# A change to a kernel

A Trainium2 kernel in raw Bass. Each change is traced through the code before it is run; then its result is given, and at the end why.

## The inputs

From the reference program:

~~~python
kernel_name = 'mk_gnn_preln_d4_gnn_r16_2e2a41'
~~~

The reference program's inputs, by name, type and shape:

~~~text
x: float32 [625, 768]
src: int32 [10000]
dst: int32 [10000]
edge_type_3: int32 [10000]
node_type_3: int32 [625]
L0_gnn_W1: float32 [768, 2048]
L0_gnn_a1_src: float32 [4, 512]
L0_gnn_a1_dst: float32 [4, 512]
L0_gnn_b1: float32 [2048]
L0_gnn_W2: float32 [2048, 768]
L0_gnn_a2_src: float32 [1, 768]
L0_gnn_a2_dst: float32 [1, 768]
L0_gnn_b2: float32 [768]
L1_gnn_W1: float32 [768, 2048]
L1_gnn_att_src1: float32 [4, 512]
L1_gnn_att_dst1: float32 [4, 512]
L1_gnn_b1: float32 [2048]
L1_gnn_W2: float32 [2048, 768]
L1_gnn_att_src2: float32 [1, 768]
L1_gnn_att_dst2: float32 [1, 768]
L1_gnn_b2: float32 [768]
L2_gnn_node_emb: float32 [3, 128]
L2_gnn_w_rel1: float32 [3, 896, 896]
L2_gnn_w_root1: float32 [896, 896]
L2_gnn_b1: float32 [896]
L2_gnn_w_rel2: float32 [3, 896, 768]
L2_gnn_w_root2: float32 [896, 768]
L2_gnn_b2: float32 [768]
L2_gnn_w_rel3: float32 [3, 768, 768]
L2_gnn_w_root3: float32 [768, 768]
L2_gnn_b3: float32 [768]
L3_gnn_W1: float32 [768, 768]
L3_gnn_a_src1: float32 [8, 96]
L3_gnn_a_dst1: float32 [8, 96]
L3_gnn_b1: float32 [768]
L3_gnn_W2: float32 [768, 768]
L3_gnn_a_src2: float32 [1, 768]
L3_gnn_a_dst2: float32 [1, 768]
L3_gnn_b2: float32 [768]
~~~

## The kernel

This version passes the check below. Parts that the changes do not touch are left out, as marked.

~~~python
import numpy as np
import concourse.bass as bass
from concourse import mybir
from contextlib import ExitStack
F32, F32R, F16, BF16 = mybir.dt.float32, mybir.dt.float32r, mybir.dt.float16, mybir.dt.bfloat16
U16, I32 = mybir.dt.uint16, mybir.dt.int32
ALU, ACT, AX = mybir.AluOpType, mybir.ActivationFunctionType, mybir.AxisListType
N, D, E, R, TD = 625, 768, 10000, 3, 128
NT = 5
P = N // NT
NP = 628
HC = NP // 2
ET = E // P
EG = 1
NG = ET // EG
SLOTS = 7
MOST = -(-ET // SLOTS)
ETP = SLOTS * MOST
LOADED = 5
BACK = 3
KW = 125
NW = R * N // KW
NB = 18
SP2 = N + 1
DOTS = 2 * NT
BANK = 512
BANKS = 8
STAGED, SPLIT = 3 * 384, 5 * 384
LOADS = 4
WMAX = 384
SLOPE, EPS, ABSENT, FLOOR = 0.2, 1e-5, -1e37, -1e30
PASSES = ((0, 0), (0, 1), (1, 0))
EARLY_K = 4
FIRST_MATRIX = {1: ("project", 1, 0, 256), 2: ("relation", 1, 0, 0, 384), 3: ("project", 3, 0, 384)}
EXACT = 4096.0
CLONES = 2
BY_ROWS = 4
GAT_HEADS = {0: (4, 512), 1: (4, 512), 3: (8, 96)}
RGCN_IN = {1: 7, 2: 7, 3: 6}
RGCN_CHUNKS = {1: ((0, 384), (384, 256), (640, 256)), 2: ((0, 384), (384, 384)), 3: ((0, 384), (384, 384))}
AGAIN_AFTER = {(0, 1): (0, 1), (0, 2): (2, 3), (1, 0): (4,)}
SCRATCH = 512
class Signals:
    def __init__(self, sems, known):
        self.sems, self.known, self.counts, self.seen = sems, known, dict.fromkeys(sems, 0), {}
    def up(self, name, *key, by=1):
        self.counts[name] += by
        self.seen[key] = (name, self.counts[name])
        return self.sems[name], by
    def same(self, key, *other):
        self.seen[other] = self.seen[key]
    def at(self, *key):
        name, value = self.known.get(key, (next(iter(self.sems)), 1))
        return self.sems[name], value
def groups(w):
    return ((0, 4, 256), (4, 1, 256)) if w <= 256 else ((0, 2, BANK), (2, 2, BANK), (4, 1, BANK))
def tick(l, h, t, lag=3):
    if t == 0:
        yield ("mask_rows", l, h, 0)
    if 0 <= t < NT:
        yield ("score_rows", l, h, t)
    if t + 1 < NT:
        yield ("mask_rows", l, h, t + 1)
    if 1 <= t <= NT:
        yield ("softmax", l, h, t - 1)
    if lag <= t < NT + lag:
        yield ("attention_T", l, h, t - lag)
def normalized(l, d):
    yield ("norm_T", l, d)
    yield ("norm_in", l, d)
def rows_of(s):
    yield ("rows", s)
    yield ("rows_lo", s)
    yield ("dots", s, 0, DOTS)
def wide_heads(l):
    heads = 4
    def chunk(h, i):
        return ("project", l, 2 * h + i, 256)
    def scored(h, d):
        yield ("mask_rows", l, h, d)
        yield ("score_rows", l, h, d)
        if d:
            yield ("softmax", l, h, d - 1)
    if l == 0:
        tiles = [(i, k) for i in range(2) for k in range(6)]
        def k_tile():
            i, k = tiles.pop(0)
            yield ("part", chunk(0, i), k, k + 1)
            yield ("split", chunk(0, i), k + 1)
            if k == 5:
                yield ("rows", chunk(0, i))
# ... lines 92 to 202 left out
            yield ("split", second, 10)
            yield ("part", second, 10, 12)
            yield ("split", second, 12)
def gat_steps(l):
    heads, dh = GAT_HEADS[l]
    if l == 3:
        yield ("project", l, 0, 384)
        yield from rows_of(("project", l, 0, 384))
        yield ("part", ("project", l, 1, 384), 0, 2)
        yield from (("score_sum", l, 0), ("spread", l, 0), ("scores", l, 0), ("mask_rows", l, 0, 0))
        yield ("project", l, 1, 384)
        yield ("split", ("project", l, 1, 384), 1)
        for t in range(heads * NT + 3):
            h, d = t // NT, t % NT
            if h > 1 and d == 2:
                yield ("elu_sum", l, h - 2, 0)
            if h < heads:
                yield ("score_rows", l, h, d)
                if d == 1 and h + 1 < heads:
                    yield ("score_sum", l, h + 1)
                if d == NT - 1 and h + 1 < heads:
                    yield ("scores", l, h + 1)
            if t + 1 < heads * NT:
                yield ("mask_rows", l, (t + 1) // NT, (t + 1) % NT)
            if 0 < t <= heads * NT:
                yield ("softmax", l, (t - 1) // NT, (t - 1) % NT)
            if t == 2:
                yield from rows_of(("project", l, 1, 384))
            if t >= 3:
                yield ("attention_T", l, (t - 3) // NT, (t - 3) % NT)
            if h > 1 and d == 2:
                yield ("elu_high", l, h - 2, 0)
            if d == 2 and h + 1 < heads:
                yield ("spread", l, h + 1)
            if h and d == 4:
                yield ("aggregate", l, h - 1, 0)
            if h > 1 and d == 0:
                yield ("aggregate_rest", l, h - 2, 0)
            if h > 1 and d == 1:
                yield ("elu", l, h - 2, 0)
        h = heads - 1
# ... lines 244 to 250 left out
    last = ("project2", l, 2, 256)
# ... lines 252 to 343 left out
    def begin(s, tiles):
        if s in FIRST_MATRIX.values():
            out["early", s] = tiles[:EARLY_K]
    for l, (heads, dh) in GAT_HEADS.items():
# ... lines 348 to 378 left out
def build(nc, I, out, known):
    ctx = ExitStack()
    with ctx:
        STEPS = list(steps())
# ... lines 383 to 393 left out
        def ring(columns):
            wide = next(first_tile[s] for s in STEPS if s[0] == "relation")
            at_col, before = [], []
            for n in range(len(W)):
                size = 256 if n < wide else WMAX
                i = (n if n < wide else n - wide) % (columns // size)
                at_col.append(i * size)
                over = [m for m in range(max(0, n - 16), n)
                        if at_col[m] < i * size + size and i * size < at_col[m] + (256 if m < wide else WMAX)]
                before.append(over[-1] if over else None)
            return at_col, before
        stage_col, stage_before = ring(STAGED)
        pair_col, pair_before = ring(SPLIT)
        def staged(n):
            _, rows, w = W[n]
            return stage[:rows, stage_col[n]:stage_col[n] + w]
        def pair(n, part, w=None):
            _, rows, width = W[n]
            return pairs[:rows, part, pair_col[n]:pair_col[n] + (w or width)]
# ... lines 413 to 431 left out
                 "norm_scale", "input_hi", "input_lo", "scores_step", "score_rows",
                 "leaky_rows", "masked", "exp_ready", "prob_step", "prob_ready", "x_bias", "att_hi",
                 "att_lo", "elu_step", "elu_exp", "x2_hi", "x2_lo", "dve_step", "count_step",
                 "bounds_step", "bounds", "count_rows", "edge_sums", "graph", "pool_const", "pool_step",
                 "x_added", "embed", "embed_hi", "mean_step", "log_counts", "log_mask",
                 "repeats", "repeat_step", "clones", "degree_rows", "stage_root", "stage_step"]
        names += [f"onehot{i}" for i in range(SLOTS)] + [f"onehot_used{i}" for i in range(SLOTS)]
        names += [f"x_first{d}" for d in range(NT)]
        dmas = ([f"weight_in{i}" for i in range(LOADS)] + [f"x_in{i}" for i in range(2)]
                + [f"x_out{i}" for i in range(2)] + [f"att_vec{i}" for i in range(2)]
                + ["edges_in", "bias_in", "bias2_in", "small_in", "counts_out0", "counts_out1", "graph_out0",
                   "graph_out1", "graph_in", "degrees_out", "degrees_in"]
                + [f"counts_back{d}" for d in range(NT)] + [f"counts_in{d}" for d in range(NT)] + [f"x2_moved{h}" for h in range(GAT_HEADS[3][0])])
        sems = {n: ctx.enter_context(nc.semaphore(n)) for n in names + dmas}
        G = Signals(sems, known)
        up, at = G.up, G.at
        base = -(-nc.sbuf_base // 32) * 32
        def sb(name, shape, dt, off):
            off = -(-off // 32) * 32
            return nc.alloc_sbuf_tensor_at(name, shape, dt, offset=base + off)
        tile_b = 2 * NP * 4
        XB = sb("XB", [128, 7, 2, NP], F32R, 0)
        o1 = 7 * tile_b
        XA = sb("XA", [128, 9, 2, NP], F32R, o1)
        og = o1 + 9 * tile_b
        def sg(name, shape, dt, size):
            nonlocal og
            t = sb(name, shape, dt, og)
            og += -(-size // 32) * 32
            return t
        Hg = sg("Hg", [P, NT, 2, 1024], F32R, NT * 2 * 1024 * 4)
        AT = sg("AT", [P, NT, 2, NP], F32R, NT * 2 * NP * 4)
# ... lines 464 to 484 left out
        MT = sb("MT", [128, R, NT, NP], F32R, ol); ol += R * NT * NP * 4
# ... lines 486 to 489 left out
        def sl(name, shape, dt, size):
            nonlocal ol
            t = sb(name, shape, dt, ol)
            ol += -(-size // 32) * 32
            return t
# ... lines 495 to 501 left out
        def sc(name, shape, dt, size):
            nonlocal oc
            t = sb(name, shape, dt, oc)
            oc += -(-size // 32) * 32
            return t
        CW = R * N + 1
# ... lines 508 to 547 left out
        oa = -(-max(og, ol) // 32) * 32
        def sa(name, shape, dt, size):
            nonlocal oa
            t = sb(name, shape, dt, oa)
            oa += -(-size // 32) * 32
            return t
        stage = sa("stage", [128, STAGED], F32, STAGED * 4)
        pairs = sa("pairs", [128, 2, SPLIT], F32R, 2 * SPLIT * 4)
        ort = oa
        mn = sa("mn", [128, 2, NP], F32, 2 * NP * 4)
        rl = sa("rl", [128, 2, NP], F32, 2 * NP * 4)
        oa += NP * 4
        xl = sb("xl", [P, 2, D], F32, ort)
        xo = sb("xo", [P, 2, D], F32, ort + 2 * D * 4)
        assert 4 * D * 4 <= 5 * NP * 4
        hn = sa("hn", [P, D], F32, D * 4)
        ident = sa("ident", [128, 128], F32, 512)
        b1t = sa("b1t", [128, 16], F32, 64)
        bns = sa("bns", [P, 2, 2, 6], F32, 96)
        mv = sa("mv", [P, 2, 2], F32, 16)
        ve = sa("ve", [P, 2, 1], F32, 8)
        rstd = sa("rstd", [P, 2, 1], F32, 8)
        nb = sa("nb", [P, 2, 1], F32, 8)
        mhalf = sa("mhalf", [P, 1], F32, 4)
        inv = sa("inv", [P, NT, R], F32, 60)
        pickc = sa("pickc", [P, NT, CLONES], F32, 4 * NT * CLONES)
        pick_id = sa("pick_id", [128, CLONES], F32, 4 * CLONES)
        once = sa("once", [128, 1], F32, 4)
        xc = sa("xc", [128, 6 * CLONES], F32, 24 * CLONES)
        most = sa("most", [128, 2], F32, 8)
# ... lines 578 to 589 left out
        assert base + oa <= nc.sbuf_usable_end, (base + oa, nc.sbuf_usable_end)
        x_scr = nc.dram_tensor("x_scratch", [3, N, D], F32).ap()
        cr_scr = nc.dram_tensor("relation_counts", [N * R, N], U16).ap()
        deg_scr = nc.dram_tensor("relation_degrees", [N * R], F32).ap()
        cn_scr = nc.dram_tensor("edge_counts", [N, NP], U16).ap()
        ps = ctx.enter_context(nc.psum_tensor("ps", [128, BANKS * BANK], F32))
        fill_of, place, user = {}, [], {}
        def slot(q):
            s0 = place[q] * BANK
            return ps[:, s0:min(s0 + 2 * BANK, BANKS * BANK)]
        def halves(q, rows, n=HC):
            return slot(q).rearrange("p (c n) -> p c n", c=2)[:rows, :, :n]
        def pitched(q):
            return slot(q)[:P, :NT * 128].rearrange("p (j c) -> p j c", j=NT)[:, :, :P]
        def h2(ap):
            return ap.rearrange("p (c n) -> p c n", c=2)
        def source(s):
            if s[0] == "project":
                return [(XB, k, 128) for k in range(6)]
            if s[0] == "project2":
                if s[1] == 3:
                    return [(XA, k, 128) for k in range(6)]
                return [(XA, k, 128) if k < 9 else (XB, k - 9, 128) for k in range(16)]
            return [((XB if s[1] == 2 else XA), k, 128) for k in range(RGCN_IN[s[1]])]
        def source_ready(s, k):
            if s[0] == "project":
                return ("input lo", s[1], NT - 1)
            if s[0] == "project2":
                return ("x2 moved", (128 * k + 127) // 96) if s[1] == 3 else ("x2 lo", s[1], k // 4, k % 4)
            if s[1] == 1:
                return ("embed lo",) if k == 6 else ("input lo", 2, NT - 1)
            c = next(c for c, (f0, w) in enumerate(RGCN_CHUNKS[s[1] - 1]) if f0 <= 128 * k < f0 + w)
            return ("stage lo", s[1] - 1, c, k - RGCN_CHUNKS[s[1] - 1][c][0] // 128)
        def row_dest(s, s0, n, part, w):
            if s[0] == "project":
                c0 = s[2] * w % 1024
                return Hg[:, s0:s0 + n, part, c0:c0 + w]
            if s[0] == "project2":
                return Hg[:, s0:s0 + n, part, s[2] * w:s[2] * w + w]
            return Hl[:rows_in(s, s0), s0:s0 + n, s[3], part, :w]
        def copied(s):
            return s[0] == "project" and s[-1] == 256
        def psum_rows(q, n, pitch, w, rows=P):
            return slot(q)[:rows, :n * pitch].rearrange("p (n c) -> p n c", n=n)[:, :, :w]
        def rows_in(s, t):
            return P + CLONES if s[0] == "relation" and t == NT - 1 else P
        def att_of(l, h):
            return XB if l == 3 and h % 2 else AT
        gat_projects = [s[1] for s in STEPS if s[0] == "rows" and s[1][0] in ("project", "project2")]
        narrow_projects = [s for s in gat_projects if s[0] == "project" and s[-1] == 256]
        def pieces(s):
            if s[0] == "project" and s[1] == 3:
                return [(4 * s[2] + i, 96 * i, 96) for i in range(4)]
            return [(s[2] if s[0] == "project2" else s[2] % 2, 0, s[3])]
        def last_piece(s):
            _, l, h = s
            heads = GAT_HEADS[l][0]
            if h == heads:
                return ("project2", l, 2, 256)
            return ("project", l, 2 * h + 1, 256) if l < 3 else ("project", l, h // 4, 384)
# ... lines 650 to 664 left out
        def agg_key(l, h, f):
            return (l, h, f) if l < 3 else (l, h)
        def x2_place(l, h, f):
            if l == 3:
                return XA, 6 + h % 3
            i = 4 * h + f
            return (XA, i) if i < 9 else (XB, i - 9)
        block = ctx.enter_context(nc.Block())
        @block.tensor
        def _(pe):
# ... lines 675 to 677 left out
            def acquire(*key, banks=2):
                q = len(place)
                fill_of[key] = q
                start = end[0]
                while start + banks > BANKS or held & set(range(start, start + banks)):
                    start = start + 1 if start < BANKS else 0
                end[0] = start + banks
                place.append(start)
                mine = range(start, start + banks)
                for last_user in sorted({user[b] for b in mine if b in user}):
                    pe.wait_ge(*at("free", last_user))
                for b in mine:
                    user[b] = q
                return q
            pe.wait_ge(*at("ident",))
            for s in STEPS:
                kind = s[0]
                if kind in ("project", "project2", "relation", "part", "early", "late"):
# ... lines 696 to 709 left out
                    for k0 in range(k_from, k_to or len(src), 2):
                        block_k = range(k0, min(k0 + 2, k_to or len(src)))
                        for g in mine:
# ... lines 713 to 717 left out
                            for k in block_k:
# ... lines 719 to 722 left out
                                if g == mine[0]:
# ... lines 724 to 726 left out
                                    if ready != waited:
# ... lines 728 to 730 left out
                                        pe.wait_ge(*at(*waited))
                                    pe.wait_ge(*at("weights lo", n))
                                for t in range(ns):
                                    m = rows_in(s, s0 + t)
# ... lines 735 to 742 left out
                            if block_k[-1] == len(src) - 1:
                                last.then_inc(*up("psum_filled", "filled", "rows", s, g))
                        if block_k[-1] == len(src) - 1:
                            G.same(("filled", "rows", s, len(gs) - 1), "weights used", n)
                        elif kind != "early":
                            last.then_inc(*up("weights_used", "weights used", n))
                    if by_rows:
                        block_k = range(len(src) - BY_ROWS, len(src))
                        for g, (s0, ns, pitch) in enumerate(gs):
                            for t in range(ns):
                                for k in block_k:
                                    X, xi, rows = src[k]
                                    n = first_tile[s] + k
                                    if s0 + t == 0:
                                        pe.wait_ge(*at(*source_ready(s, k)))
                                        pe.wait_ge(*at("weights lo", n))
                                    for i, (a, b) in enumerate(PASSES):
                                        last = mm(slot(qs[g])[:P, t * pitch:t * pitch + w],
                                                  X[:rows, xi, a, P * (s0 + t):P * (s0 + t) + P], pair(n, b),
                                                  start=False, stop=k == block_k[-1] and i == 2, skip_group_check=True)
                                    if s0 + t == NT - 1 and k < block_k[-1]:
                                        last.then_inc(*up("weights_used", "weights used", n))
                                last.then_inc(*up("psum_filled", "row filled", s, s0 + t))
                            G.same(("row filled", s, s0 + ns - 1), "filled", "rows", s, g)
                        G.same(("row filled", s, NT - 1), "weights used", n)
# ... lines 768 to 771 left out
                elif kind == "spread":
                    q = acquire(*s)
                    pe.wait_ge(*at("scores col", *s[1:]))
                    hb = heads_order[s[1:]] % 2
                    for j in range(NT):
                        last = nc.tensor.transpose(slot(q)[:P, 128 * j:128 * j + P],
                                                   asad[:, hb, 0, j:j + 1].to_broadcast([P, P]), ident[:P, :P])
                    last.then_inc(*up("psum_filled", "filled", *s))
                elif kind in ("attention_T", "mean_T"):
                    M = prob if kind == "attention_T" else mean
                    d = s[-1]
                    q = acquire(*s)
                    pe.wait_ge(*at("rows ready", *s))
                    for j in range(NT):
                        m = P + CLONES if kind == "mean_T" and j == NT - 1 else P
                        last = nc.tensor.transpose(slot(q)[:m, 128 * j:128 * j + P], M[:, d, P * j:P * j + m],
                                                   ident[:P, :P])
                    last.then_inc(*up("psum_filled", "filled", *s))
                elif kind == "degrees":
                    q = acquire(*s)
                    pe.wait_ge(*at("inverse degrees"))
                    for j in range(NT):
                        last = nc.tensor.transpose(slot(q)[:, 128 * j:128 * j + P],
                                                   inv[:, j, s[1]:s[1] + 1].to_broadcast([P, 128]), ident[:P, :P])
                    last.then_inc(*up("psum_filled", "filled", *s))
                elif kind == "repeats":
                    q = acquire(*s)
                    pe.wait_ge(*at("ones"))
                    for d in range(NT):
                        pe.wait_ge(*at("repeats in", d))
                        for c in range(2):
                            last = mm(halves(q, 128)[:, c, :], ones16[:, :], repeats[:, d, HC * c:HC * c + HC],
                                      start=d == 0, stop=d == NT - 1)
                    last.then_inc(*up("psum_filled", "filled", *s))
                elif kind in ("aggregate", "aggregate_rest"):
                    _, l, h, f = s
# ... lines 808 to 812 left out
                    for c in ((0, 1) if l < 3 else (0,) if first_half else (1,)):
                        if f == 0:
                            pe.wait_ge(*at("att lo", l, h, 2 + 2 * c))
                        for t in range(NT):
                            for i, (a, b) in enumerate(PASSES):
# ... lines 818 to 820 left out
                    if l < 3 or not first_half:
                        last.then_inc(*up("psum_filled", "filled", *key))
                elif kind == "output":
                    _, l, d = s
                    q = acquire(*s)
                    pe.wait_ge(*at("att lo", l, GAT_HEADS[l][0], d))
                    for c in range(2):
                        for t in range(NT):
# ... lines 829 to 832 left out
                        if c == 0 and (l, d) == (3, NT - 1):
                            last.then_inc(*up("psum_filled", "filled first half", *s))
                    last.then_inc(*up("psum_filled", "filled", *s))
                elif kind == "norm_T":
                    q = acquire(*s)
                    pe.wait_ge(*at("norm rows", *s[1:]))
                    rows = hn if s[1] else h_first[:, s[2]]
                    for k in range(6):
# ... lines 841 to 970 left out
                        last.then_inc(*up("psum_filled", "filled", "combine_tile", c, d, r))
# ... lines 972 to 976 left out
            def load_weights(upto):
                while loaded[0] < min(upto, len(W)):
                    n = loaded[0]
                    ap = W[n][0]
                    if stage_before[n] is not None:
                        sp.wait_ge(*at("weights lo", stage_before[n]))
                    sp.dma_start(staged(n), ap).then_inc(
                        *up(f"weight_in{n % LOADS}", "weights in", n, by=16))
                    loaded[0] += 1
# ... lines 986 to 1045 left out
            def split_lo(upto):
                while split[0] < min(upto, len(W)):
                    n = split[0]
                    pool.wait_ge(*at("weights hi", n))
                    nc.gpsimd.tensor_tensor(pair(n, 1), staged(n), pair(n, 0).bitcast(F32), ALU.subtract).then_inc(
                        *up("weights_lo", "weights lo", n))
                    split[0] += 1
# ... lines 1053 to 1080 left out
            def log_mask(again, d, whole, b):
                pool.wait_ge(*at("log counts", again, d))
                nc.gpsimd.tensor_tensor(lnc[:, d, :N], lnc[:, d, :N], whole[:, b, :N], ALU.add).then_inc(
                    *up("log_mask", "mask", again, d))
# ... lines 1085 to 1120 left out
        def _(act):
            A = nc.scalar.activation
            split = [0]
            def split_hi(upto):
                while split[0] < min(upto, len(W)):
                    n = split[0]
                    act.wait_ge(*at("weights in", n))
                    if pair_before[n] is not None:
                        act.wait_ge(*at("weights used", pair_before[n]))
                    A(pair(n, 0), staged(n), ACT.Copy).then_inc(
                        *up("weights_hi", "weights hi", n))
                    split[0] += 1
# ... lines 1133 to 1149 left out
            def load_vectors(i):
                s = gat_projects[i]
                if i >= 2:
                    act.wait_ge(*at("vectors read", i - 2))
                w = s[3]
                for v, name in enumerate(("a1", "a2")[s[0] == "project2"] + x for x in ("src", "dst")):
                    src = I[f"{name}_{s[1]}"][s[2] * w:s[2] * w + w]
                    act.dma_start(ab[:, i % 2, v, :w], src.partition_broadcast(P)).then_inc(
                        *up(f"att_vec{i % 2}", "vectors in", i, v, by=16))
            def store_x(i, ap, dst):
                act.dma_start(dst, ap).then_inc(*up(f"x_out{i % 2}", "x stored", i, by=16))
            def norm_rows(n, x_ap):
                b = n % 2
                act.wait_ge(*at("norm shift", n))
                l, d = norm_list[n]
                if l:
                    act.wait_ge(*at("filled", "norm_T", *norm_list[n - 1]))
                A(hn[:, :] if l else h_first[:, d], x_ap, ACT.Relu, bias=nb[:, b, :], scale=rstd[:, b, :]).then_inc(
                    *up("norm_rows", "norm rows", *norm_list[n]))
            def row_hi(s, w):
                for g, (s0, ns, pitch) in enumerate(groups(w)):
# ... lines 1171 to 1173 left out
                    q = fill_of["rows", s, g]
                    A(row_dest(s, s0, ns, 0, w), psum_rows(q, ns, pitch, w, rows_in(s, s0)), ACT.Copy).then_inc(
                        *up("hi_ready", "rows hi", s, g))
                    if copied(s):
# ... lines 1178 to 1180 left out
                        if s[1] and s[2] == g == 0:
                            act.wait_ge(*at("x and bias", xr["output", s[1] - 1, NT - 1]))
                        A(full[:, s0:s0 + ns, :], psum_rows(q, ns, pitch, w), ACT.Copy).then_inc(
                            *up("hi_ready", "rows full", s, g))
                        G.same(("rows full", s, g), "free", q)
            def log_self(d):
                b, wb = d % 2, 1 - d % 2
                act.wait_ge(*at("edge counts", d))
                if d >= 2:
                    act.wait_ge(*at("mask", False, d - 2))
                A(cw[:, wb, :N], cn[:, b, :N], ACT.Ln, bias=tiny[:, :]).then_inc(
                    *up("log_counts", "log edges", d))
                act.wait_ge(*at("self loops", d))
                act.wait_ge(*at("log edges", d))
                A(cw[:, wb, P * d:P * d + P], diag[:, b, :], ACT.Ln, bias=tiny[:, :]).then_inc(
                    *up("log_counts", "log counts", False, d))
            def log_counts(again, d, whole):
                act.wait_ge(*at("at least one", again, d))
                A(whole[:, d % 2, :N], whole[:, d % 2, :N], ACT.Ln).then_inc(
                    *up("log_counts", "log counts", again, d))
            def transposed_hi(s, dest, name):
                d = s[-1]
                act.wait_ge(*at("filled", *s))
                A(dest[:P, 0:NT, 0, P * d:P * d + P], pitched(fill_of[s]), ACT.Copy).then_inc(
                    *up("att_hi", name + " hi", *s[1:]))
            act.dma_start(b1t[:, :16], I["b1_0"]).then_inc(*up("bias_in", "b1 in", 0, by=16))
            for d in range(NT):
                act.dma_start(x_first[:, d], I["x"][P * d:P * d + P, :]).then_inc(
                    *up(f"x_first{d}", "x in", d, by=16))
            for s in STEPS:
                kind = s[0]
                split_hi(split_limit(s))
                if kind == "load_x":
                    i = xr[s]
                    norm_rows(s[1], x_first[:, s[1]])
                    G.same(("norm rows", 0, s[1]), "x read", i)
                    if s[1] == NT - 1:
                        load_vectors(0)
# ... lines 1219 to 1229 left out
                elif kind == "norm_in":
                    l, d = s[1:]
                    q = fill_of["norm_T", l, d]
                    X = XA if l == 2 else XB
                    act.wait_ge(*at("filled", "norm_T", l, d))
                    A(X[:, 0:6, 0, P * d:P * d + P].rearrange("p (b k) c -> p b k c", b=2),
                      halves(q, 128, 3 * P).rearrange("p b (k c) -> p b k c", k=3), ACT.Copy).then_inc(
                        *up("input_hi", "input hi", l, d))
                elif kind == "rows":
# ... lines 1239 to 1241 left out
                    if kind != "relation":
# ... lines 1243 to 1245 left out
                        if kind == "project2" and s[2] == 0 and s[1] < 3:
                            act.wait_ge(*at("elu sum", agg_order[s[1], GAT_HEADS[s[1]][0] - 1, 3]))
                            bias = I[f"b1_{s[1] + 1}"]
                            act.dma_start(b1t[:, :bias.shape[1]], bias).then_inc(
                                *up("bias_in", "b1 in", s[1] + 1, by=16))
                elif kind == "scores":
# ... lines 1252 to 1257 left out
                    for i, scale in enumerate((1.0, SLOPE)):
                        A(asb[:, i, :N].rearrange("p (j c) -> p j c", j=NT), pitched(fill_of["spread", l, h]), ACT.Copy,
                          scale=scale).then_inc(*up("score_rows", "scores", n, i))
                    G.same(("scores", n, 1), "score rows", l, h)
                    G.same(("scores", n, 1), "free", fill_of["spread", l, h])
# ... lines 1263 to 1275 left out
                elif kind == "attention_T":
                    l, h, d = s[1:]
                    if d == 0:
                        if l == 3 and h < 2:
                            act.wait_ge(*at("filled", "rows", ("project", 3, 1, 384), 2))
                        elif l == 3:
                            act.wait_ge(*at("filled", "aggregate", l, h - 2, 0))
                        elif h or l:
                            prev = ("aggregate", l, h - 1, 3) if h else ("output", 0, NT - 1)
                            act.wait_ge(*at("filled", *prev))
                    transposed_hi(s, att_of(l, h), "att")
                    if (l, h, d) == (1, 4, NT - 1):
                        act.dma_start(nti[:, :], I["node_type"].partition_broadcast(R)).then_inc(
                            *up("small_in", "types in", by=16))
                        act.dma_start(emf[:, :], I["emb"]).then_inc(*up("small_in", "emb in", by=16))
                elif kind == "mean_T":
                    r, d = s[1:]
                    q = fill_of[s]
                    act.wait_ge(*at("filled", *s))
                    if (r, d) == (0, 0):
                        act.wait_ge(*at("MT pad"))
                    A(MT[:P, r, 0:NT - 1, P * d:P * d + P], pitched(q)[:, 0:NT - 1], ACT.Copy)
                    A(MT[:P + CLONES, r, NT - 1, P * d:P * d + P],
                      slot(q)[:P + CLONES, 128 * (NT - 1):128 * (NT - 1) + P], ACT.Copy).then_inc(
                        *up("att_hi", "mean hi", r, d))
                    G.same(("mean hi", r, d), "free", q)
                elif kind == "degrees":
                    act.wait_ge(*at("filled", *s))
                    A(degrees[:, s[1], :N].rearrange("p (j c) -> p j c", j=NT),
                      slot(fill_of[s])[:, :NT * 128].rearrange("p (j c) -> p j c", j=NT)[:, :, :P],
                      ACT.Copy).then_inc(*up("degree_rows", "degree rows", s[1]))
                    G.same(("degree rows", s[1]), "free", fill_of[s])
                elif kind == "elu":
# ... lines 1309 to 1313 left out
                    act.wait_ge(*at("b1 in", l))
                    act.wait_ge(*at("filled", "aggregate", *s[1:]))
                    if n >= 2:
                        act.wait_ge(*at("elu sum", n - 2))
                    if (h, f) == (0, 0) and l:
                        for b in range(2):
# ... lines 1320 to 1323 left out
                elif kind == "elu_high":
                    l, h, f = s[1:]
                    n = agg_order[s[1:]]
                    m = 128 if l < 3 else 96
                    act.wait_ge(*at("elu sum", n))
                    if l == 3 and h >= 3:
                        act.wait_ge(*at("x2 moved", h - 3))
                    X, xi = x2_place(l, h, f)
                    A(X[:m, xi, 0, :], rl[:m, n % 2, :], ACT.Copy).then_inc(*up("x2_hi", "x2 hi", n))
                elif kind == "output":
                    l, d = s[1:]
# ... lines 1335 to 1408 left out
        def _(dve):
            V = nc.vector
            last_tile = None
            junks, picks_done = [0], [0]
            def stats(n, x_ap):
                b = n % 2
                if n >= 2:
                    dve.wait_ge(*at("norm scale", n - 2))
                for i in range(2):
                    V.bn_stats(bns[:, b, i, :], x_ap[:, 384 * i:384 * i + 384]).then_inc(
                        *up("dve_step", "half stats", n, i))
                dve.wait_ge(*at("half stats", n, 1))
                V.bn_aggr(mv[:, b, :], bns[:, b, :, :].rearrange("p a c -> p (a c)")).then_inc(
                    *up("norm_stats", "norm stats", n))
            bound_steps = iter(range(50))
            def step(instruction):
                key = ("bounds step", next(bound_steps))
                instruction.then_inc(*up("bounds_step", *key))
                dve.wait_ge(*at(*key))
            def minus_hi(out_ap, whole, hi_ap):
                return V.tensor_tensor(out_ap, whole, hi_ap.bitcast(F32), ALU.subtract)
            def finish_tile():
                nonlocal last_tile
                if last_tile is not None:
                    X, xi, m, b, hi, lo = last_tile
                    dve.wait_ge(*at(*hi))
                    if lo[0] == "stage lo":
                        V.scalar_tensor_tensor(out=X[:, xi, 1, :], in0=rl[:, b, :], scalar=0.0,
                                               in1=X[:, xi, 0, :].bitcast(F32), op0=ALU.max,
                                               op1=ALU.subtract).then_inc(*up("x2_lo", *lo))
                    else:
                        minus_hi(X[:m, xi, 1, :], rl[:m, b, :], X[:m, xi, 0, :]).then_inc(*up("x2_lo", *lo))
                last_tile = None
            def transposed_lo(s, dest, name):
                d = s[-1]
                dve.wait_ge(*at(name + " hi", *s[1:]))
                c = slice(P * d, P * d + P)
                minus_hi(dest[:P, 0:NT, 1, c], pitched(fill_of[s]), dest[:P, 0:NT, 0, c]).then_inc(
                    *up("att_lo", name + " lo", *s[1:]))
                G.same((name + " lo", *s[1:]), "free", fill_of[s])
            def sum_relations(d):
# ... lines 1450 to 1454 left out
                T = V.tensor_tensor
# ... lines 1456 to 1466 left out
            def pick_columns(out_of, rows, n, picked=picked):
                for j in range(CLONES):
                    k = picks_done[0]
                    picks_done[0] += 1
                    if k >= 2:
                        dve.wait_ge(*at("pick", k - 2))
                    V.tensor_tensor_reduce(out=picked[:n, k % 2, :N], in0=rows, in1=pick[:n, j, :N], scale=1.0,
                                           scalar=0.0, op0=ALU.mult, op1=ALU.add, accum_out=out_of(j)).then_inc(
                        *up("stage_step", "pick", k))
                return "pick", picks_done[0] - 1
# ... lines 1477 to 1501 left out
            def score_pads(again):
                V.memset(asb[:, :, N:NP], 0.0).then_inc(*up("graph", "score pad", again))
                V.memset(lnc[:, :, N:NP], FLOOR).then_inc(*up("graph", "mask pad", again))
                dve.wait_ge(*at("mask pad", again))
            def mask_again(d):
                if d == 0:
                    dve.wait_ge(*at("stage lo", 2, 1, 2))
                    score_pads(True)
                    dve.wait_ge(*at("graph in"))
                counts = cg_four[:, d, :N] if d < NT - 1 else cg_last[:, :N]
                V.tensor_scalar(lnc[:, d, :N], counts, 0.0, ABSENT, ALU.is_equal, ALU.mult).then_inc(
                    *up("graph", "absent", True, d))
                if d >= 2:
                    dve.wait_ge(*at("mask", True, d - 2))
                V.tensor_scalar(cw_again[:, d % 2, :N], counts, 1.0, None, ALU.max).then_inc(
                    *up("graph", "at least one", True, d))
            V.memset(cn[:, :, N:NP], 0).then_inc(*up("graph", "cn pad"))
            V.memset(repeats[:, :, N:NP], 0.0)
            V.memset(tiny[:, :], -1.0 / FLOOR)
            V.memset(ones16[:, :], 1.0).then_inc(*up("repeats", "ones"))
            V.memset(AT[:, :, :, N:NP].bitcast(F32), 0.0).then_inc(*up("graph", "AT pad"))
            score_pads(False)
            for s in STEPS:
                kind = s[0]
                if kind not in ("mask_rows", "score_rows", "softmax", "attention_T", "aggregate", "elu", "elu_high", "combine", "relation_sum", "part",
                                "split", "early", "late", "spread", "split_to", "norm_T") or (kind == "attention_T" and s[1] < 3):
                    finish_tile()
                if kind == "load_x":
                    i = xr[s]
                    dve.wait_ge(*at("x in", i))
                    stats(s[1], x_first[:, s[1]])
                elif kind == "norm_in":
                    l, d = s[1:]
                    q = fill_of["norm_T", l, d]
                    X = XA if l == 2 else XB
                    dve.wait_ge(*at("input hi", l, d))
                    c = slice(P * d, P * d + P)
                    if l == 2:
# ... lines 1540 to 1551 left out
                    if l == 2 and d == NT - 1:
                        whole = xc[:, :].rearrange("p (k j) -> p k j", j=CLONES)
                        dve.wait_ge(*at("clone rows", d))
                        V.tensor_copy(XA[:, 0:6, 0, N:N + CLONES], whole).then_inc(*up("repeat_step", "clone hi"))
                        dve.wait_ge(*at("clone hi"))
                        minus_hi(XA[:, 0:6, 1, N:N + CLONES], whole, XA[:, 0:6, 0, N:N + CLONES]).then_inc(
                            *up("clones", "clones in"))
# ... lines 1559 to 1660 left out
                    def note(instruction):
                        key = ("repeat", next(n))
                        instruction.then_inc(*up("repeat_step", *key))
                        dve.wait_ge(*at(*key))
# ... lines 1665 to 1762 left out
                elif kind == "mask_rows":
# ... lines 1764 to 1767 left out
                    if n >= NT:
                        dve.wait_ge(*at("filled", "attention_T", *list(soft_order)[n - NT]))
                    if h == 0:
                        dve.wait_ge(*at("mask", l == 3, d))
# ... lines 1772 to 1775 left out
                    l, h, d = s[1:]
                    n = soft_order[s[1:]]
                    dve.wait_ge(*at("leaky rows", n))
                    V.tensor_tensor_reduce(out=prob[:, d, :N + 1], in0=prob[:, d, :N + 1], in1=lnc[:, d, :N + 1],
                                           scale=-1.0, scalar=-FLOOR, op0=ALU.add, op1=ALU.min,
                                           accum_out=mx[:, d:d + 1]).then_inc(*up("masked", "masked", n))
                elif kind == "softmax":
                    l, h, d = s[1:]
                    n = soft_order[s[1:]]
                    dve.wait_ge(*at("exp", n))
                    V.reciprocal(rden[:, d:d + 1], den[:, d:d + 1]).then_inc(*up("prob_step", "rden", n))
                elif kind == "attention_T":
                    transposed_lo(s, att_of(*s[1:3]), "att")
                elif kind == "elu":
                    l, h, f = s[1:]
                    n = agg_order[s[1:]]
                    m = 128 if l < 3 else 96
                    q = fill_of[("aggregate", *s[1:])]
                    bcol = 4 * h + f if l < 3 else h
                    dve.wait_ge(*at("elu exp", n))
                    V.tensor_scalar(mn[:m, n % 2, :], mn[:m, n % 2, :], 1.0, -1.0, ALU.min, ALU.add).then_inc(
                        *up("elu_step", "elu min", n))
                elif kind == "elu_sum":
                    l, h, f = s[1:]
                    n = agg_order[s[1:]]
# ... lines 1801 to 1803 left out
                    dve.wait_ge(*at("b1 in", l))
                    dve.wait_ge(*at("elu min", n))
                    V.scalar_tensor_tensor(out=h2(rl[:m, n % 2, :]), in0=halves(q, m), scalar=b1t[:m, bcol:bcol + 1],
                                           in1=h2(mn[:m, n % 2, :]), op0=ALU.add, op1=ALU.max).then_inc(
# ... lines 1808 to 1810 left out
                elif kind == "output":
# ... lines 1812 to 1820 left out
                    if d == 0:
                        dve.wait_ge(*at("masked", soft_order[l, GAT_HEADS[l][0], NT - 1]))
                    if (l, d) == (3, NT - 1):
                        for c in range(2):
# ... lines 1825 to 1923 left out
                        dve.wait_ge(*at("filled", "combine_tile", c, d, r))
# ... lines 1925 to 1943 left out
                    dve.wait_ge(*at("filled", "combine_tile", 1, NT - 1, R - 1))
# ... lines 1945 to 1947 left out
def describe(nc, inputs):
    arrays = {}
    for name, a in inputs.items():
        arrays[name] = nc.dram_tensor(f"in_{name}", a.shape, mybir.dt.from_np(a.dtype), kind="ExternalInput").ap()
    return arrays, nc.dram_tensor("out_x", (N, D), F32, kind="ExternalOutput").ap()
# ... lines 1953 to 1973 left out
def kernel(**inputs):
    import concourse.bacc as bacc
    from concourse.bass_utils import run_bass_kernel_spmd
    arrays = laid_out({n: np.asarray(a) for n, a in inputs.items()})
    known = {}
    for _ in range(2):
        nc = bacc.Bacc("TRN2", target_bir_lowering=False, num_devices=1, dynamic_dma_scratch_size=SCRATCH)
        I, out = describe(nc, arrays)
        known = build(nc, I, out, known)
    r = run_bass_kernel_spmd(nc, [{f"in_{n}": a for n, a in arrays.items()}], core_ids=[0])
    return r.results[0]["out_x"]
~~~

## The check

Each version is built for the chip and then run in the instruction-level simulator with its race detector on. The run must end, and the outputs must be finite and agree with the reference within bounds. A version can fail by a data race, a semaphore race, a deadlock, NaN or inf, wrong values, a read of memory that it has not written, or a refusal by the build. The simulator fills memory that was never written with NaN and refuses most reads of bytes that still belong to an earlier tile.

## Change 1, to the kernel above

~~~diff
--- before.py
+++ after.py
@@ -34,6 +34,7 @@
 FIRST_MATRIX = {1: ("project", 1, 0, 256), 2: ("relation", 1, 0, 0, 384), 3: ("project", 3, 0, 384)}
 EXACT = 4096.0
 CLONES = 2
+LOW_BY_PE = (3, 4)
 BY_ROWS = 4
 GAT_HEADS = {0: (4, 512), 1: (4, 512), 3: (8, 96)}
 RGCN_IN = {1: 7, 2: 7, 3: 6}
@@ -212,7 +213,7 @@
         yield from (("score_sum", l, 0), ("spread", l, 0), ("scores", l, 0), ("mask_rows", l, 0, 0))
         yield ("project", l, 1, 384)
         yield ("split", ("project", l, 1, 384), 1)
-        for t in range(heads * NT + 3):
+        for t in range(heads * NT + 4):
             h, d = t // NT, t % NT
             if h > 1 and d == 2:
                 yield ("elu_sum", l, h - 2, 0)
@@ -224,11 +225,13 @@
                     yield ("scores", l, h + 1)
             if t + 1 < heads * NT:
                 yield ("mask_rows", l, (t + 1) // NT, (t + 1) % NT)
+            if t >= 4 and (t - 4) % NT in LOW_BY_PE:
+                yield ("att_minus", l, (t - 4) // NT, (t - 4) % NT)
             if 0 < t <= heads * NT:
                 yield ("softmax", l, (t - 1) // NT, (t - 1) % NT)
             if t == 2:
                 yield from rows_of(("project", l, 1, 384))
-            if t >= 3:
+            if 3 <= t < heads * NT + 3:
                 yield ("attention_T", l, (t - 3) // NT, (t - 3) % NT)
             if h > 1 and d == 2:
                 yield ("elu_high", l, h - 2, 0)
@@ -441,7 +444,7 @@
                 + [f"x_out{i}" for i in range(2)] + [f"att_vec{i}" for i in range(2)]
                 + ["edges_in", "bias_in", "bias2_in", "small_in", "counts_out0", "counts_out1", "graph_out0",
                    "graph_out1", "graph_in", "degrees_out", "degrees_in"]
-                + [f"counts_back{d}" for d in range(NT)] + [f"counts_in{d}" for d in range(NT)] + [f"x2_moved{h}" for h in range(GAT_HEADS[3][0])])
+                + [f"counts_back{d}" for d in range(NT)] + [f"counts_in{d}" for d in range(NT)] + ["att_lo_act", "minus_one"] + [f"x2_moved{h}" for h in range(GAT_HEADS[3][0])])
         sems = {n: ctx.enter_context(nc.semaphore(n)) for n in names + dmas}
         G = Signals(sems, known)
         up, at = G.up, G.at
@@ -562,6 +565,7 @@
         assert 4 * D * 4 <= 5 * NP * 4
         hn = sa("hn", [P, D], F32, D * 4)
         ident = sa("ident", [128, 128], F32, 512)
+        minus = sa("minus", [128, 128], F32R, 512)
         b1t = sa("b1t", [128, 16], F32, 64)
         bns = sa("bns", [P, 2, 2, 6], F32, 96)
         mv = sa("mv", [P, 2, 2], F32, 16)
@@ -599,8 +603,10 @@
             return ps[:, s0:min(s0 + 2 * BANK, BANKS * BANK)]
         def halves(q, rows, n=HC):
             return slot(q).rearrange("p (c n) -> p c n", c=2)[:rows, :, :n]
-        def pitched(q):
-            return slot(q)[:P, :NT * 128].rearrange("p (j c) -> p j c", j=NT)[:, :, :P]
+        def pitched(q, c0=0):
+            return slot(q)[:P, :NT * 128].rearrange("p (j c) -> p j c", j=NT)[:, :, c0:c0 + P]
+        def by_pe(s):
+            return int(s[:2] == ("attention_T", 3) and s[2] < GAT_HEADS[3][0] and s[3] in LOW_BY_PE)
         def h2(ap):
             return ap.rearrange("p (c n) -> p c n", c=2)
         def source(s):
@@ -784,8 +790,18 @@
                     pe.wait_ge(*at("rows ready", *s))
                     for j in range(NT):
                         m = P + CLONES if kind == "mean_T" and j == NT - 1 else P
-                        last = nc.tensor.transpose(slot(q)[:m, 128 * j:128 * j + P], M[:, d, P * j:P * j + m],
-                                                   ident[:P, :P])
+                        o = 128 * j + by_pe(s)
+                        last = mm(slot(q)[:m, o:o + P], M[:, d, P * j:P * j + m], ident[:P, :P], is_transpose=True,
+                                  start=j in (0, 4) or not by_pe(s), stop=True, skip_group_check=True)
+                    last.then_inc(*up("psum_filled", "filled", *s))
+                elif kind == "att_minus":
+                    q, d = fill_of["attention_T", *s[1:]], s[-1]
+                    pe.wait_ge(*at("minus one"))
+                    pe.wait_ge(*at("att hi", *s[1:]))
+                    for j0, nj in ((0, 4), (4, 1)):
+                        last = mm(slot(q)[:P, 128 * j0:128 * (j0 + nj)].rearrange("p (j c) -> p j c", j=nj)[:, :, :P + 1],
+                                  minus[:P, :P], att_of(*s[1:3])[:P, j0:j0 + nj, 0, P * d - 1:P * d + P],
+                                  start=False, stop=True, skip_group_check=True)
                     last.then_inc(*up("psum_filled", "filled", *s))
                 elif kind == "degrees":
                     q = acquire(*s)
@@ -1201,8 +1217,10 @@
             def transposed_hi(s, dest, name):
                 d = s[-1]
                 act.wait_ge(*at("filled", *s))
-                A(dest[:P, 0:NT, 0, P * d:P * d + P], pitched(fill_of[s]), ACT.Copy).then_inc(
+                A(dest[:P, 0:NT, 0, P * d:P * d + P], pitched(fill_of[s], by_pe(s)), ACT.Copy).then_inc(
                     *up("att_hi", name + " hi", *s[1:]))
+            act.wait_ge(*at("ident"))
+            A(minus[:, :], ident[:, :], ACT.Copy, scale=-1.0).then_inc(*up("minus_one", "minus one"))
             act.dma_start(b1t[:, :16], I["b1_0"]).then_inc(*up("bias_in", "b1 in", 0, by=16))
             for d in range(NT):
                 act.dma_start(x_first[:, d], I["x"][P * d:P * d + P, :]).then_inc(
@@ -1288,6 +1306,12 @@
                         act.dma_start(nti[:, :], I["node_type"].partition_broadcast(R)).then_inc(
                             *up("small_in", "types in", by=16))
                         act.dma_start(emf[:, :], I["emb"]).then_inc(*up("small_in", "emb in", by=16))
+                elif kind == "att_minus":
+                    q, d = fill_of["attention_T", *s[1:]], s[-1]
+                    act.wait_ge(*at("filled", *s))
+                    A(att_of(*s[1:3])[:P, 0:NT, 1, P * d:P * d + P], pitched(q, 1), ACT.Copy).then_inc(
+                        *up("att_lo_act", "att lo", *s[1:]))
+                    G.same(("att lo", *s[1:]), "free", q)
                 elif kind == "mean_T":
                     r, d = s[1:]
                     q = fill_of[s]
@@ -1523,7 +1547,7 @@
             score_pads(False)
             for s in STEPS:
                 kind = s[0]
-                if kind not in ("mask_rows", "score_rows", "softmax", "attention_T", "aggregate", "elu", "elu_high", "combine", "relation_sum", "part",
+                if kind not in ("mask_rows", "score_rows", "softmax", "attention_T", "aggregate", "elu", "elu_high", "combine", "relation_sum", "part", "att_minus",
                                 "split", "early", "late", "spread", "split_to", "norm_T") or (kind == "attention_T" and s[1] < 3):
                     finish_tile()
                 if kind == "load_x":
@@ -1785,7 +1809,8 @@
                     dve.wait_ge(*at("exp", n))
                     V.reciprocal(rden[:, d:d + 1], den[:, d:d + 1]).then_inc(*up("prob_step", "rden", n))
                 elif kind == "attention_T":
-                    transposed_lo(s, att_of(*s[1:3]), "att")
+                    if not by_pe(s):
+                        transposed_lo(s, att_of(*s[1:3]), "att")
                 elif kind == "elu":
                     l, h, f = s[1:]
                     n = agg_order[s[1:]]
~~~

### Trace

1. The diff, hunk by hunk.
 - Constant `LOW_BY_PE = (3, 4)`.
 - `gat_steps(3)`: the loop bound goes from heads*NT+3 to heads*NT+4. A new step `att_minus` is yielded one trip after its `attention_T`, and `attention_T` gains an upper guard.
 - Two semaphores, `att_lo_act` and `minus_one`.
 - SBUF tile `minus` [128,128] F32R, 512 bytes per partition.
 - `pitched(q, c0)` gains a column shift, and `by_pe(s)` returns 0 or 1.
 - PE: transposes go through `mm(..., is_transpose=True)` at offset 128*j + by_pe, with a chosen `start`. A new branch accumulates minus the high part.
 - ACT: the high copy reads shifted, `minus` is made, and a new branch copies the low part.
 - DVE: `att_minus` joins the kinds that skip `finish_tile`, and `transposed_lo` is skipped for by_pe tiles.

2. The step loop, heads = 8, NT = 5. The first `att_minus` is at t=7, (t-4)=3, giving (3,0,3). Then t=8 gives (3,0,4). In the middle, t=22 gives 18, so (3,3,3). The last, t=43, gives 39, so (3,7,4). `attention_T` runs t=3..42, tiles 0..39. At t=43, h=8 and d=3: `h < heads` is false, `t + 1 < 40` is false, and no branch for d=0, 1, 2 or 4 fires. Only `att_minus` is added, with no stray step for head 8.

3. Is a low part consumed before its step? `aggregate` of h-1 comes at t=5h+4, and `att_minus` (h-1,4) comes at t=4+5(h-1)+4=5h+3. The subtraction is issued one trip ahead. For h=7 it falls in the last trip, t=43; the steps after the loop are partly left out.

4. PSUM bits for a by_pe tile. Transposes write columns 128j+1..128j+125. j=0..3 end at 509, inside bank 0 of the slot; j=4 is 513..637 in bank 1. `start=j in (0, 4)` clears each bank once. j=1..3 then meet clear bits and overwrite, setting the bits of their own columns. The Trainium skill's PSUM page says an fp32 transpose did set the bits on its outputs, and `prob` is transposed as fp32. A start on j=1 would have cleared j=0's bits, but that is excluded here. The slot stays ready for adding.

5. The subtraction for d=3. Output for j0=0 is 4 runs of 126 columns at 0, 128, 256, 384, which is 504 elements within one bank. For j0=4 it is 126 columns at 512, the next bank. Moving is `P * d - 1:P * d + P` = 374..499, 126 columns; d=4 gives 499..624. Output column 0 of each run takes -hi of the previous tile and column 1+c takes -hi[P*d+c]. Does column 0 add onto stale data? Its bit was cleared by the start and no transpose covers it, so it is overwritten with a finite number. The reader `pitched(q, 1)` takes columns 1..125 and never sees it. d=0, which would need column -1, is not in `LOW_BY_PE`.

6. Is the sign and layout right? `minus[:P,:P]` is -I, so the product is -hi with partitions unchanged. The slot holds the transpose as [p, j, 1+c], the same layout as `dest[:P, j, 0, P*d+c]`. The sum is x - hi, the old DVE value.

7. Operands. Stationary is 125 partitions by 125 columns F32R; existing products also use 125-column F32R stationaries. Moving is F32R, at most 504 columns, below 512. Both are in SBUF with dim 0 as partitions. ACT reads PSUM and writes SBUF, which is allowed. The definition of `mm` lies in left-out lines, so its handling of `is_transpose` cannot be read.

8. Initialisation of `minus`. ACT waits `at("ident")`, writes all 128x128 and signals `minus one`. PE waits for it before use. The writer of `ident` is left out; PE needs only [:P,:P], while ACT reads all 128 rows. Whether all rows are filled is not printed. Copy needs no special table.

9. Reads of the high part. PE waits `att hi` for d. Column P*d-1 belongs to d-1, signalled on the same `att_hi` counter by the earlier ACT instruction, so the larger count covers it. At d=3 that column is 374, written for d=2.

10. PSUM collision between ACT's high read and PE's accumulation? PE waits `att hi` of that tile, whose increment rides on the read itself. ACT then waits `filled` for `att_minus` before reading low. DVE no longer touches these slots. Closed both ways.

11. Slot reuse: could PE acquire the same banks between transpose and subtraction and wait for a `free` that the later subtraction feeds? For d=3, `attention_T` is in a trip with t%5=1 and the subtraction is in t%5=2 before any acquire. For d=4, `attention_T` is at t%5=2, then `spread` acquires two banks, then the subtraction runs at t%5=3. One acquire advances the ring to other banks out of eight. `aggregate` comes only in t%5=4. No cycle arises, and `free` is set by ACT's low copy.

12. Split counters for `att lo`. PE waits 2+2c: c=0 uses d=2 on DVE's `att_lo`; c=1 uses d=4 on `att_lo_act`, whose count includes d=3. The c=0 half is columns 0..313, covered by d=0..2. The c=1 half also needs d=2, already waited by the c=0 half. Head 8 has `s[2] < 8` false, so `output` still waits on DVE tiles.

13. Overwriting a buffer's low part. ACT at d=0 waits `filled aggregate` of h-2, signalled after the second half, and its later low write follows in its FIFO. For head 8, DVE rewrites AT after head 6's ACT lows: PE waited for those lows, ACT waited for that aggregate, and DVE waits ACT's new `att hi`. The write-after-write chain is complete.

14. Waits removed from DVE: `att hi` for d=3 and 4. `mask_rows` keeps its own wait on `filled attention_T`, `softmax` waits `exp`, and `elu` waits `elu exp`. `finish_tile` waits the high copy. The lines at 1764-1767 in `mask_rows` and at 1801-1803 are not printed.

15. Space grows by 512 bytes; the total cannot be formed from the printed lines.

16. No fault stands in the printed lines. The riskiest access is the accumulation onto transposed data; `start=j in (0, 4) or not by_pe(s)` with PE's wait on `att hi` closes it. Residual risk lies in unseen space, `mm` and DVE waits. The forecast is a pass.

Verdict before the run: it passes the check (chance of passing: 80 in 100).

### Result

The version passed the check. It also gave the right result on a Trainium2 chip.

## Why change 1 passed

A near version failed with a data race:

~~~text
RaceCondition: Single-core race (core 0)
READ(XB_49) without proper synchronization with prior op WRITE(XB_49) which is Activation instruction #1137, but this READ is only synchronized with Activation instructions through #1135.
Prior Instruction I-17383 : ACT Activation wait:S[psum_filled]>=415 out=[dt.float32r@XB_49_set+500:[[8792, 125], [1256, 5], [1, 125]]] in=[dt.float32@ps_set+2049:[[4096, 125], [128, 5], [1, 125]], 0, 1, 0] func=ActivationFunctionType.Copy  update:S[att_hi]++1
[cut]
~~~

From that version to this one:

~~~diff
--- before.py
+++ after.py
@@ -214,5 +214,5 @@
         yield ("project", l, 1, 384)
         yield ("split", ("project", l, 1, 384), 1)
-        for t in range(heads * NT + 3):
+        for t in range(heads * NT + 4):
             h, d = t // NT, t % NT
             if h > 1 and d == 2:
@@ -232,5 +232,5 @@
             if t == 2:
                 yield from rows_of(("project", l, 1, 384))
-            if t >= 3:
+            if 3 <= t < heads * NT + 3:
                 yield ("attention_T", l, (t - 3) // NT, (t - 3) % NT)
             if h > 1 and d == 2:
~~~

The tightest place is the last trip of the layer-3 loop. Trip t yields `att_minus` for tile t-4 and `attention_T` for tile t-3, so `att_minus` for tile 39, (3,7,4), needs t=43. `range(heads * NT + 4)` provides it, and `3 <= t < heads * NT + 3` keeps that trip from yielding a stray (3,8,0).

The near version stops at t=42: the high copy of (3,7,4) is issued, but its subtraction and low copy are not. No `up` then records `"att lo", 3, 7, 4`. In the printed code, `self.known.get(key, (next(iter(self.sems)), 1))` turns the wait for that key into value 1 of the first semaphore, which does not order the read behind this tile.

The message fits. Its prior write goes to `XB_49_set+500`, d=4 of an odd head, from `ps_set+2049`, a slot shifted by one column, and it increments `att_hi`. Every odd head before 7 has its `att_minus` inside the loop, so the head is 7. The message does not name the reader; it is likely the PE aggregate of head 7.

In the passing version, the subtraction waits for `att hi`, ACT's low copy waits for the subtraction, and the aggregate waits for `att lo`. That chain orders both parts before the read.

The trace in hindsight. The forecast was right. Steps 2 and 3 decided it: they ran the loop to t=43, placed (3,7,4) there and asked whether the low part comes before the aggregate. Step 12 linked the `att lo` wait to the ACT counter, though no step noted that a missing key falls back silently to another semaphore. The closing step named accumulation onto the transposed data as riskiest, while the near version broke at the loop's end. Steps 3, 7, 8, 13, 14 and 15 rested partly on left-out lines. The pass settles for this version the doubts about space, `mm` with `is_transpose`, the rows of `ident` and the unseen DVE waits; the correct result on the chip supports the accumulation of steps 4 to 6.

To carry over. When a change adds a stage one trip behind another in a software-pipelined loop, check that the bound gives the new stage its last tile and that the older stages are guarded in the extra trip. Where wait keys are looked up with a default, also check that every awaited key is still signalled.
